# Full pre-norm attention plus top-2 mixture-of-experts layer, hand-synchronised over five engines, with split-precision attention scores and expert-sorted token tiles

A Trainium2 kernel in raw Bass, reviewed for correctness before it was run.

## The reference

~~~python
import numpy as np
import jax
import jax.numpy as jnp
def _softmax(x, axis=-1):
    return jax.nn.softmax(x, axis=axis)
def _gelu(x):
    return jax.nn.gelu(x, approximate=True)
def _silu(x):
    return jax.nn.silu(x)
def _sigmoid(x):
    return jax.nn.sigmoid(x)
def _layernorm(x, axis=-1, eps=1e-05):
    m = jnp.mean(x, axis=axis, keepdims=True)
    v = jnp.var(x, axis=axis, keepdims=True)
    return (x - m) / jnp.sqrt(v + eps)
def _scatter_add(tgt, idx, src, axis=0):
    return tgt.at[idx].add(src)
def _segment_sum(src, seg, n):
    return jax.ops.segment_sum(src, seg, n)
kernel_name = 'mk_seq_preln_d1_jaxref_r8_dae108'
def setup_inputs(seed: int=0):
    np.random.seed(seed)
    _w = jnp.asarray
    def _L0_attn_setup():
        import jax, jax.numpy as jnp
        import numpy as np
        HIDDEN = 512
        HEADS = 32
        D_K = HIDDEN // HEADS
        key = jax.random.key(seed)
        ks = jax.random.split(key, 5)
        scale = 1.0 / np.sqrt(HIDDEN)
        x = jax.random.normal(ks[0], (2, 256, HIDDEN), dtype=jnp.float32)
        w_q = jax.random.uniform(ks[1], (HIDDEN, HIDDEN), jnp.float32, -scale, scale)
        w_k = jax.random.uniform(ks[2], (HIDDEN, HIDDEN), jnp.float32, -scale, scale)
        w_v = jax.random.uniform(ks[3], (HIDDEN, HIDDEN), jnp.float32, -scale, scale)
        w_o = jax.random.uniform(ks[4], (HIDDEN, HIDDEN), jnp.float32, -scale, scale)
        return {'x': x, 'w_q': w_q, 'w_k': w_k, 'w_v': w_v, 'w_o': w_o}
    _L0_attn_in = _L0_attn_setup()
    def _L0_ffn_setup():
        import jax, jax.numpy as jnp
        import numpy as np
        H, F, E, K = (512, 800, 8, 2)
        B, S = (1, 64)
        key = jax.random.key(seed)
        k0, k1, k2, k3, k4 = jax.random.split(key, 5)
        x = jax.random.normal(k0, (B, S, H), dtype=jnp.float32)
        gate_w = jax.random.normal(k1, (E, H), dtype=jnp.float32) * 0.02
        w1 = jax.random.normal(k2, (E, F, H), dtype=jnp.float32) * 0.02
        w3 = jax.random.normal(k3, (E, F, H), dtype=jnp.float32) * 0.02
        w2 = jax.random.normal(k4, (E, H, F), dtype=jnp.float32) * 0.02
        return {'x': x, 'gate_w': gate_w, 'w1': w1, 'w2': w2, 'w3': w3}
    _L0_ffn_in = _L0_ffn_setup()
    _d = {'L0_attn_x': _L0_attn_in['x'], 'L0_attn_w_q': _L0_attn_in['w_q'], 'L0_attn_w_k': _L0_attn_in['w_k'], 'L0_attn_w_v': _L0_attn_in['w_v'], 'L0_attn_w_o': _L0_attn_in['w_o'], 'L0_ffn_gate_w': _L0_ffn_in['gate_w'], 'L0_ffn_w1': _L0_ffn_in['w1'], 'L0_ffn_w2': _L0_ffn_in['w2'], 'L0_ffn_w3': _L0_ffn_in['w3']}
    _x0 = _d['L0_attn_x']
    _d['L0_attn_x'] = jax.random.normal(jax.random.fold_in(jax.random.key(seed), 1), (2, 512, 512), dtype=_x0.dtype)
    del _x0
    return _d
def reference(L0_attn_x, L0_attn_w_q, L0_attn_w_k, L0_attn_w_v, L0_attn_w_o, L0_ffn_gate_w, L0_ffn_w1, L0_ffn_w2, L0_ffn_w3):
    def _L0_attn_ref(x, w_q, w_k, w_v, w_o):
        import jax, jax.numpy as jnp
        import numpy as np
        HIDDEN = 512
        HEADS = 32
        D_K = HIDDEN // HEADS
        B, S, _ = x.shape
        def proj(w):
            y = jnp.einsum('bsd,ed->bse', x, w)
            return y.reshape(B, S, HEADS, D_K).transpose(0, 2, 1, 3)
        q, k, v = (proj(w_q), proj(w_k), proj(w_v))
        scores = jnp.einsum('bhqd,bhkd->bhqk', q, k) / jnp.sqrt(jnp.float32(D_K))
        attn = jax.nn.softmax(scores, axis=-1)
        out = jnp.einsum('bhqk,bhkd->bhqd', attn, v)
        out = out.transpose(0, 2, 1, 3).reshape(B, S, HIDDEN)
        return jnp.einsum('bse,oe->bso', out, w_o)
    def _L0_ffn_ref(x, gate_w, w1, w2, w3):
        import jax, jax.numpy as jnp
        import numpy as np
        H, F, E, K = (512, 800, 8, 2)
        B, S = (1, 64)
        b, s, h = x.shape
        xt = x.reshape(-1, h)
        T = xt.shape[0]
        logits = xt @ gate_w.T
        probs = jax.nn.softmax(logits, axis=-1)
        top_vals, top_idx = jax.lax.top_k(probs, K)
        top_vals = top_vals / jnp.sum(top_vals, axis=-1, keepdims=True)
        w_full = jnp.zeros((T, E), dtype=xt.dtype).at[jnp.arange(T)[:, None], top_idx].add(top_vals)
        h1 = jnp.einsum('th,efh->tef', xt, w1)
        h3 = jnp.einsum('th,efh->tef', xt, w3)
        act = jax.nn.silu(h1) * h3
        expert_out = jnp.einsum('tef,ehf->teh', act, w2)
        y = jnp.einsum('te,teh->th', w_full, expert_out)
        return y.reshape(b, s, h)
    x = L0_attn_x
    x = x + _L0_attn_ref(_layernorm(x, axis=-1), L0_attn_w_q, L0_attn_w_k, L0_attn_w_v, L0_attn_w_o)
    x = x + _L0_ffn_ref(_layernorm(x, axis=-1), L0_ffn_gate_w, L0_ffn_w1, L0_ffn_w2, L0_ffn_w3)
    return x
_drawn_inputs = setup_inputs
def setup_inputs(seed=0):
    import zlib
    import numpy as np
    out = dict(_drawn_inputs(seed))
    spreads = {}
    factors = {'L0_attn_w_q': 5.831,
     'L0_attn_w_k': 4.907,
     'L0_attn_w_v': 3.023,
     'L0_attn_w_o': 3.0,
     'L0_ffn_gate_w': 3.956,
     'L0_ffn_w1': 3.502,
     'L0_ffn_w2': 3.421,
     'L0_ffn_w3': 3.413}
    for name, (base, spread) in spreads.items():
        noise = np.random.default_rng([zlib.crc32(name.encode()), seed]).standard_normal(out[name].shape)
        drawn = base * np.exp(spread * noise) if base else spread * noise
        out[name] = jnp.asarray(drawn.astype(out[name].dtype))
    for name, factor in factors.items():
        out[name] = (out[name] * factor).astype(out[name].dtype)
    return out
~~~

## The kernel

A first version; none has passed the check yet.

The kernel computes the whole layer in one program. It normalises and projects x, runs 32-head attention in 16 groups of four heads, and adds the residual. It then normalises again, routes each token to two of eight experts, sorts tokens into 23 tiles of 128 rows by scatter, runs the gated feed-forward per tile with that tile's weights, and gathers the results back.
Scores use float32r matmuls on stacked high and low parts of q and k, so three products share one pass. The negated row maximum rides along as a 49th contraction row. A ones block beside V yields the softmax sums. Later-phase buffers reuse the SBUF of earlier phases, and explicit semaphores order everything.

~~~python
import concourse.bass as bass
from concourse import mybir
from contextlib import ExitStack
P = 128
B, S, HID = 2, 512, 512
NH, D = 32, 16
T = B * S
NT = T // P
TPB = S // P
HC = HID // P
E, F, TOPK = 8, 800, 2
FH = F // 2
FC = -(-F // P)
FTAIL = F - (FC - 1) * P
GH = 4
NG = B * NH // GH
UNITS = 8
PROD = 3
ROWS = PROD * D
RING = 4
MT = (T * TOPK - E) // P + E
EPS = 1e-5
def moe_layer(nc: bass.Bass, x, wq, wk, wv, wo, gw, w13, w2, w2t, out):
    f32, f32r, bf16 = mybir.dt.float32, mybir.dt.float32r, mybir.dt.bfloat16
    i32, u32 = mybir.dt.int32, mybir.dt.uint32
    ALU, ACT, AX = mybir.AluOpType, mybir.ActivationFunctionType, mybir.AxisListType
    xs_dram = nc.dram_tensor("xs_sorted", [MT * P, HID], f32, kind="Internal").ap()
    ys_dram = nc.dram_tensor("ys_sorted", [MT * P, HID], f32, kind="Internal").ap()
    ctx = ExitStack()
    with ctx:
        def sem(name):
            return ctx.enter_context(nc.semaphore(name))
        def sb(c, name, shape, dt=f32):
            return c.enter_context(nc.sbuf_tensor(name, shape, dt))
        ident = sb(ctx, "ident", [P, P])
        ones_b = sb(ctx, "ones_b", [P, P], bf16)
        before_b = sb(ctx, "before_b", [P, P], bf16)
        stats = sb(ctx, "stats", [P, NT, 6])
        aggr = sb(ctx, "aggr", [P, NT, 2])
        rstd = sb(ctx, "rstd", [P, NT])
        neg_max = sb(ctx, "neg_max", [P, 2, 4 * GH])
        max_rows = sb(ctx, "max_rows", [4 * GH, 2, P], f32r)
        q_hi = sb(ctx, "q_hi", [P, NT, S], f32r)
        q_lo = sb(ctx, "q_lo", [P, NT, S], f32r)
        k_hi = sb(ctx, "k_hi", [P, NT, S], f32r)
        k_lo = sb(ctx, "k_lo", [P, NT, S], f32r)
        o_all = q_hi[:, :, :].bitcast(f32)
        wo_sb = q_lo[:, 0:HC, :].bitcast(f32)
        gathered = [t[:, :, :].bitcast(f32) for t in (k_hi, k_lo)]
        att = ExitStack()
        qs = [sb(att, f"q_stack{r}", [P, 2, S], f32r) for r in range(RING)]
        ks = [sb(att, f"k_stack{r}", [P, 2, S], f32r) for r in range(RING)]
        v_ones = sb(att, "v_ones", [P, NT, NH, 2 * D])
        o_norm = sb(att, "o_norm", [P, 2, S])
        sums = sb(att, "sums", [P, S])
        pro = ExitStack()
        wq_sb = sb(pro, "wq_sb", [P, HC, HID])
        wk_sb = sb(pro, "wk_sb", [P, HC, HID])
        wv_sb = sb(pro, "wv_sb", [P, HC, HID])
        x_sb = sb(pro, "x_sb", [P, NT, HID])
        xn_sb = sb(pro, "xn_sb", [P, TPB, HID])
        xnT = sb(pro, "xnT", [P, HC, T])
        pro.close()
        probs_t = sb(att, "probs_t", [P, 2, GH, TPB, S])
        att.close()
        x1 = sb(ctx, "x1", [P, NT, HID])
        xn2 = sb(ctx, "xn2", [P, NT, HID])
        xn2T = sb(ctx, "xn2T", [P, 2, HC, P])
        gw_sb = sb(ctx, "gw_sb", [P, HC, E])
        w13_sb = [sb(ctx, f"w13_sb{r}", [P, HC, 2 * F]) for r in range(2)]
        w2_sb = [sb(ctx, f"w2_sb{r}", [P, FC, HID]) for r in range(2)]
        xg = sb(ctx, "xg", [P, 2, HID])
        xgT = sb(ctx, "xgT", [P, HC, P])
        gate = sb(ctx, "gate", [P, F])
        act = sb(ctx, "act", [P, F])
        actT = sb(ctx, "actT", [P, FC, P])
        y_sb = sb(ctx, "y_sb", [P, 2, HID])
        e_of = sb(ctx, "e_of", [P, NT, E])
        e_before = sb(ctx, "e_before", [P, E, E])
        tile_of = sb(ctx, "tile_of", [P, MT, E])
        lmax = sb(ctx, "lmax", [P, NT])
        lsh = sb(ctx, "lsh", [P, NT, E])
        pe_ = sb(ctx, "pe_", [P, NT, E])
        psums = sb(ctx, "psums", [P, NT])
        prec = sb(ctx, "prec", [P, NT])
        pr = sb(ctx, "pr", [P, NT, E])
        top = sb(ctx, "top", [P, NT, E])
        top_i = sb(ctx, "top_i", [P, NT, E], u32)
        top_f = sb(ctx, "top_f", [P, NT, E])
        wsum = sb(ctx, "wsum", [P, NT])
        wrec = sb(ctx, "wrec", [P, NT])
        wtok = sb(ctx, "wtok", [P, TOPK, NT])
        pick = sb(ctx, "pick", [P, TOPK, NT, E])
        picks = sb(ctx, "picks", [P, NT, E], bf16)
        n_i = sb(ctx, "n_i", [P, E], i32)
        c_i = sb(ctx, "c_i", [P, E], i32)
        c_f = sb(ctx, "c_f", [P, E])
        c_bef = sb(ctx, "c_bef", [P, E, E])
        first = sb(ctx, "first", [P, E])
        ends = sb(ctx, "ends", [P, E])
        slot_e = sb(ctx, "slot_e", [P, NT, E])
        slot_p = sb(ctx, "slot_p", [P, TOPK, NT, E])
        slot_f = sb(ctx, "slot_f", [P, TOPK, NT])
        slot_i = sb(ctx, "slot_i", [P, TOPK, NT], u32)
        passed = sb(ctx, "passed", [P, MT, E])
        tile_f = sb(ctx, "tile_f", [P, MT])
        tile_i = sb(ctx, "tile_i", [P, MT], i32)
        ps4 = ctx.enter_context(nc.psum_tensor("ps4", [P, 4, 512], f32))
        ps2 = ctx.enter_context(nc.psum_tensor("ps2", [P, 2, 512], f32))
        ps_o = ctx.enter_context(nc.psum_tensor("ps_o", [P, 512], f32))
        ps_m = ctx.enter_context(nc.psum_tensor("ps_m", [P, 512], f32))
        banks = [ps4[:, i, :] for i in range(4)] + [ps2[:, i, :] for i in range(2)] + [ps_o[:, :], ps_m[:, :]]
        NB = len(banks)
        s_x = [sem(f"s_x{b}") for b in range(B)]
        s_wq, s_wk, s_wv, s_wo, s_gw = (sem(n) for n in ("s_wq", "s_wk", "s_wv", "s_wo", "s_gw"))
        s_const = sem("s_const")
        s_dve = sem("s_dve")
        s_var, s_std = sem("s_var"), sem("s_std")
        s_xn = sem("s_xn")
        s_job = sem("s_job")
        s_ja = sem("s_ja")
        s_jd = sem("s_jd")
        s_stack = [sem(f"s_stack{r}") for r in range(RING)]
        s_row = [sem(f"s_row{r}") for r in range(RING)]
        s_sn = sem("s_sn")
        s_mx = sem("s_mx")
        s_mt = sem("s_mt")
        s_mr = sem("s_mr")
        s_st = sem("s_st")
        s_ex = sem("s_ex")
        s_pv = sem("s_pv")
        s_on = sem("s_on")
        s_oc = [sem(f"s_oc{r}") for r in range(2)]
        s_zero = sem("s_zero")
        s_zt = sem("s_zt")
        s_zs = sem("s_zs")
        s_op, s_res, s_xn2, s_t2, s_t2e, s_lg = (sem(n) for n in ("s_op", "s_res", "s_xn2", "s_t2", "s_t2e", "s_lg"))
        s_lsh, s_lex, s_pick, s_rank, s_slot = (sem(n) for n in ("s_lsh", "s_lex", "s_pick", "s_rank", "s_slot"))
        s_scat = sem("s_scat")
        s_w13 = [sem(f"s_w13_{r}") for r in range(2)]
        s_w2 = [sem(f"s_w2_{r}") for r in range(2)]
        s_xg = [sem(f"s_xg{r}") for r in range(2)]
        s_l1, s_l2, s_xt, s_at = (sem(n) for n in ("s_l1", "s_l2", "s_xt", "s_at"))
        s_xe, s_ae, s_ad, s_silu, s_act, s_ye = (sem(n) for n in ("s_xe", "s_ae", "s_ad", "s_silu", "s_act", "s_ye"))
        s_ys = [sem(f"s_ys{r}") for r in range(2)]
        s_g = [sem(f"s_g{n}") for n in range(2)]
        s_half, s_fin, s_out = sem("s_half"), sem("s_fin"), sem("s_out")
        jobs = []
        for b in range(B):
            jobs += [("t", b, i) for i in range(TPB)]
            jobs += [(kind, b, i) for kind in "qk" for i in range(HC)]
            jobs += [("v", b, i) for i in range(TPB)]
        n_of = {j: n for n, j in enumerate(jobs)}
        a_count = [n + 1 for n in range(len(jobs))]
        d_count, c = [], 0
        for j in jobs:
            c += j[0] in "qk"
            d_count.append(c)
        def job_read(eng, n):
            if jobs[n][0] in "qk":
                eng.wait_ge(s_jd, d_count[n])
            eng.wait_ge(s_ja, a_count[n])
        def head_at(g, j):
            return 64 * (j % 2), j // 2
        def scores_at(u2):
            j, qt = divmod(u2, TPB)
            return j, qt, (j % 2) * 8 + (j // 2) * TPB + qt
        block = ctx.enter_context(nc.Block())
        @block.sync
        def _(sp):
            x_t = x.rearrange("(n p) h -> p n h", p=P)
            sp.dma_start(x_sb[:, 0:TPB, :], x_t[:, 0:TPB, :]).then_inc(s_x[0], 16)
            sp.dma_start(wq_sb[:, :, :], wq.rearrange("p (c e) -> p c e", c=HC)).then_inc(s_wq, 16)
            sp.dma_start(wk_sb[:, :, :], wk.rearrange("p (c e) -> p c e", c=HC)).then_inc(s_wk, 16)
            sp.dma_start(x_sb[:, TPB:NT, :], x_t[:, TPB:NT, :]).then_inc(s_x[1], 16)
            sp.dma_start(wv_sb[:, :, :], wv.rearrange("p (c e) -> p c e", c=HC)).then_inc(s_wv, 16)
            sp.wait_ge(s_const, 5)
            for s in range(-3, NG + 1):
                g = s + 3
                if g < NG:
                    b, r = g // 8, g % RING
                    if s >= 1:
                        sp.wait_ge(s_st, UNITS * s)
                    h0, slot = 64 * (g % 2), g // 2
                    last = jobs[n_of[("k", b, (g // 2) % HC)]]
                    sp.wait_ge(s_jd, d_count[n_of[last]])
                    for par in range(2):
                        for part, (qsrc, ksrc) in enumerate(((q_hi, k_hi), (q_lo, k_hi), (q_hi, k_lo))):
                            for p in range(2):
                                lo = h0 + 32 * par + D * p
                                dst = slice(64 * par + D * part, 64 * par + D * (part + 1))
                                sp.dma_start(qs[r][dst, p, :].bitcast(f32), qsrc[lo:lo + D, slot, :].bitcast(f32)).then_inc(s_stack[r], 16)
                                sp.dma_start(ks[r][dst, p, :].bitcast(f32), ksrc[lo:lo + D, slot, :].bitcast(f32)).then_inc(s_stack[r], 16)
                g = s + 2
                if 0 <= g < NG:
                    r = g % RING
                    sp.wait_ge(s_mr, g + 1)
                    for par in range(2):
                        row = 64 * par + ROWS
                        sp.dma_start(qs[r][row:row + 1, :, :].bitcast(f32).rearrange("a p (t c) -> a (p t) c", c=P),
                                     max_rows[8 * par:8 * par + 8, g % 2, :].bitcast(f32)).then_inc(s_row[r], 16)
                g = s - 1
                if g >= 0:
                    sp.wait_ge(s_on, g + 1)
                    for j in range(GH):
                        lo = 64 * (g % 2) + D * j
                        sp.dma_start(o_all[lo:lo + D, g // 2, :],
                                     o_norm[32 * j:32 * j + D, g % 2, :]).then_inc(s_oc[g % 2], 16)
                if g == 8:
                    sp.dma_start(wo_sb, wo.rearrange("p (c e) -> p c e", c=HC)).then_inc(s_wo, 16)
            sp.wait_ge(s_pv, NG)
            sp.wait_ge(s_on, NG)
            sp.dma_start(x1[:, :, :], x_t).then_inc(s_x[0], 16)
            sp.dma_start(gw_sb[:, :, :], gw.rearrange("p (c e) -> p c e", c=HC)).then_inc(s_gw, 16)
            sp.wait_ge(s_slot, 1)
            def loads(i, r):
                e = sp.value_load(tile_i[0:1, bass.ds(i, 1)], min_val=0, max_val=E - 1)
                sp.dma_start(xg[:, r, :], xs_dram[bass.ds(i * P, P), :]).then_inc(s_xg[r], 16)
                sp.dma_start(w13_sb[r][:, :, :].rearrange("p c f -> p (c f)"),
                             w13[bass.ds(e, 1), :, :].rearrange("a p n -> (a p) n")).then_inc(s_w13[r], 16)
                return e
            def loads2(e, r):
                sp.dma_start(w2_sb[r][:, 0:FC - 1, :].rearrange("p c f -> p (c f)"),
                             w2[bass.ds(e, 1), :, :].rearrange("a p n -> (a p) n")).then_inc(s_w2[r], 16)
                sp.dma_start(w2_sb[r][0:FTAIL, FC - 1, :],
                             w2t[bass.ds(e, 1), :, :].rearrange("a p n -> (a p) n")).then_inc(s_w2[r], 16)
            def store(i, r):
                sp.wait_ge(s_ye, i + 1)
                sp.dma_start(ys_dram[bass.ds(i * P, P), :], y_sb[:, r, :]).then_inc(s_ys[r], 16)
            sp.wait_ge(s_scat, 16 * NT * TOPK)
            for i in range(2):
                loads2(loads(i, i), i)
            def step(i, r):
                sp.wait_ge(s_l1, i + 1)
                e = loads(i + 2, r)
                sp.wait_ge(s_l2, i + 1)
                loads2(e, r)
                store(i, r)
            with sp.Fori(0, (MT - 3) // 2) as m:
                step(2 * m, 0)
                step(2 * m + 1, 1)
            i = MT - 3
            step(i, i % 2)
            for i in (MT - 2, MT - 1):
                store(i, i % 2)
            for t in range(NT):
                sp.wait_ge(s_fin, t + 1)
                sp.dma_start(out[t * P:(t + 1) * P, :], x1[:, t, :]).then_inc(s_out, 16)
            sp.wait_ge(s_out, 16 * NT)
        @block.gpsimd
        def _(pool):
            pool.memset(ident[:, :], 0.0).then_inc(s_zero, 1)
            pool.memset(before_b[:, :], 1.0).then_inc(s_zero, 1)
            pool.wait_ge(s_zero, 2)
            pool.affine_select(out=ident[:, :], in_=ident[:, :], compare_op=ALU.not_equal, fill=1.0,
                               base=0, pattern=[[-1, P]], channel_multiplier=1).then_inc(s_const, 1)
            pool.affine_select(out=before_b[:, :], in_=before_b[:, :], compare_op=ALU.is_gt, fill=0.0,
                               base=0, pattern=[[1, P]], channel_multiplier=-1).then_inc(s_const, 1)
            pool.memset(ones_b[:, :], 1.0).then_inc(s_const, 1)
            pool.memset(v_ones[:, :, :, D:2 * D], 1.0).then_inc(s_const, 1)
            for r in range(RING):
                last = pool.memset(ks[r][:, :, :].bitcast(f32), 1.0)
            last.then_inc(s_const, 1)
            pool.wait_ge(s_pv, NG)
            pool.wait_ge(s_on, NG)
            pool.memset(w13_sb[0][:, :, :], 0.0).then_inc(s_zt, 1)
            pool.iota(e_of[:, :, :], pattern=[[0, NT], [1, E]], base=0, channel_multiplier=0,
                      allow_small_or_imprecise_dtypes=True).then_inc(s_const, 1)
            pool.iota(tile_of[:, :, :], pattern=[[1, MT], [0, E]], base=0, channel_multiplier=0,
                      allow_small_or_imprecise_dtypes=True).then_inc(s_const, 1)
            pool.memset(e_before[:, :, :], 1.0).then_inc(s_zt, 1)
            pool.wait_ge(s_zt, 2)
            pool.affine_select(out=e_before[:, :, :], in_=e_before[:, :, :], compare_op=ALU.is_gt, fill=0.0,
                               base=0, pattern=[[1, E], [-1, E]], channel_multiplier=0).then_inc(s_const, 1)
            xs_t = xs_dram.rearrange("(n p) h -> p n h", p=P)
            zeros = w13_sb[0][:, :, :].rearrange("p c f -> p (c f)")
            n0 = 0
            while n0 < MT:
                n = min(12, MT - n0)
                pool.dma_start(xs_t[:, n0:n0 + n, :],
                               zeros[:, 0:n * HID].rearrange("p (n h) -> p n h", n=n)).then_inc(s_zs, 16)
                n0 += n
            pool.wait_ge(s_zs, 16 * 2)
            pool.wait_ge(s_slot, 1)
            for t in range(NT):
                for k in range(TOPK):
                    pool.indirect_dma_start(
                        out=xs_dram[:, :], out_offset=bass.IndirectOffsetOnAxis(ap=slot_i[:, k, t:t + 1], axis=0),
                        in_=xn2[:, t, :], in_offset=None).then_inc(s_scat, 16)
            for r in range(2):
                pool.wait_ge(s_ys[r], 16 * ((MT + 1 - r) // 2))
            for t in range(NT):
                for k in range(TOPK):
                    pool.indirect_dma_start(
                        out=gathered[k][:, t, :], out_offset=None, in_=ys_dram[:, :],
                        in_offset=bass.IndirectOffsetOnAxis(ap=slot_i[:, k, t:t + 1], axis=0)).then_inc(s_g[k], 16)
        @block.tensor
        def _(pe):
            pe.wait_ge(s_const, 5)
            for n, (kind, b, i) in enumerate(jobs):
                if n >= NB:
                    job_read(pe, n - NB)
                o = banks[n % NB]
                if kind == "t":
                    pe.wait_ge(s_xn, b * TPB + i + 1)
                    for c in range(HC):
                        last = pe.transpose(o[:, c * P:(c + 1) * P], xn_sb[:, i, c * P:(c + 1) * P], ident[:, :])
                elif kind in "qk":
                    w = wq_sb if kind == "q" else wk_sb
                    pe.wait_ge(s_wq if kind == "q" else s_wk, 16)
                    pe.wait_ge(s_ja, a_count[n_of[("t", b, TPB - 1)]])
                    for c in range(HC):
                        last = pe.matmul(o, w[:, c, i * P:(i + 1) * P], xnT[:, c, b * S:(b + 1) * S],
                                         start=(c == 0), stop=(c == HC - 1))
                else:
                    pe.wait_ge(s_wv, 16)
                    t0 = b * S + i * P
                    for c in range(HC):
                        last = pe.matmul(o, xnT[:, c, t0:t0 + P], wv_sb[:, c, :],
                                         start=(c == 0), stop=(c == HC - 1))
                last.then_inc(s_job, 1)
            for n in range(len(jobs) - NB, len(jobs)):
                job_read(pe, n)
            def pv(g, half):
                if half == 0 and g >= 1:
                    pe.wait_ge(s_on, g)
                for kc in (2 * half, 2 * half + 1):
                    for j in range(GH):
                        last = pe.matmul(ps_o[32 * j:32 * j + 32, :],
                                         v_ones[:, (g // 8) * TPB + kc, (g % 8) * GH + j, :],
                                         probs_t[:, g % 2, j, kc, :], start=(kc == 0), stop=(kc == TPB - 1),
                                         tile_position=(0, 32 * j))
                if half:
                    last.then_inc(s_pv, 1)
            for s in range(-2, NG + 1):
                ga = s + 2
                if ga < NG:
                    pe.wait_ge(s_stack[ga % RING], 16 * 24 * (ga // RING + 1))
                if 0 <= s < NG:
                    pe.wait_ge(s_row[s % RING], 32 * (s // RING + 1))
                if s >= 1:
                    pe.wait_ge(s_ex, UNITS * s)
                for u in range(UNITS):
                    if 0 <= s < NG:
                        n = s * UNITS + u
                        if n >= 2:
                            pe.wait_ge(s_ex, n - 1)
                        j, kc2 = divmod(u, 2)
                        base, p = head_at(s, j)
                        for c in range(2):
                            kc = 2 * kc2 + c
                            last = pe.matmul(ps4[:, 2 * (n % 2) + c, :],
                                             ks[s % RING][base:base + ROWS + 1, p, kc * P:(kc + 1) * P],
                                             qs[s % RING][base:base + ROWS + 1, p, :], start=True, stop=True)
                        last.then_inc(s_st, 1)
                    if ga < NG:
                        for c in range(2):
                            j, qt, _ = scores_at(2 * u + c)
                            n = ga * 16 + 2 * u + c
                            base, p = head_at(ga, j)
                            if n >= 2:
                                pe.wait_ge(s_mx, n - 1)
                            pe.matmul(ps2[:, n % 2, :], qs[ga % RING][base:base + ROWS, p, qt * P:(qt + 1) * P],
                                      ks[ga % RING][base:base + ROWS, p, :], start=True, stop=True).then_inc(s_sn, 1)
                    if s >= 1 and u in (3, 7):
                        pv(s - 1, u // 4)
                if ga < NG:
                    pe.wait_ge(s_mx, 16 * (ga + 1))
                    if ga >= 1:
                        pe.wait_ge(s_mr, ga)
                    pe.transpose(ps_m[0:4 * GH, 0:P], neg_max[:, ga % 2, :], ident[:, :]).then_inc(s_mt, 1)
            pe.wait_ge(s_wo, 16)
            for r in range(2):
                pe.wait_ge(s_oc[r], 16 * GH * NG // 2)
            for t in range(NT):
                if t >= 4:
                    pe.wait_ge(s_res, t - 3)
                b, qt = divmod(t, TPB)
                for c in range(HC):
                    last = pe.matmul(ps4[:, t % 4, :], o_all[:, b * HC + c, qt * P:(qt + 1) * P], wo_sb[:, c, :],
                                     start=(c == 0), stop=(c == HC - 1))
                last.then_inc(s_op, 1)
            pe.wait_ge(s_gw, 16)
            for t in range(NT):
                pe.wait_ge(s_xn2, t + 1)
                if t >= 2:
                    pe.wait_ge(s_t2e, t - 1)
                for c in range(HC):
                    last = pe.transpose(ps2[:, t % 2, c * P:(c + 1) * P], xn2[:, t, c * P:(c + 1) * P], ident[:, :])
                last.then_inc(s_t2, 1)
                pe.wait_ge(s_t2e, t + 1)
                for c in range(HC):
                    last = pe.matmul(ps_o[:, t * E:(t + 1) * E], xn2T[:, t % 2, c, :], gw_sb[:, c, :],
                                     start=(c == 0), stop=(c == HC - 1))
                last.then_inc(s_lg, 1)
            pe.wait_ge(s_pick, 1)
            pk = picks[:, :, :].rearrange("p t e -> p (t e)")
            for d in range(1, NT):
                pe.matmul(ps_m[:, d * E:NT * E], ones_b[:, :], pk[:, 0:(NT - d) * E],
                          start=(d == 1), stop=False, skip_group_check=True)
            pe.matmul(ps_m[:, 0:NT * E], before_b[:, :], pk, start=False, stop=True, skip_group_check=True)
            for t in range(NT):
                last = pe.matmul(ps2[:, 0, 0:E], ones_b[:, :], pk[:, t * E:(t + 1) * E],
                                 start=(t == 0), stop=(t == NT - 1))
            last.then_inc(s_rank, 1)
            def rows_in(i, r, n):
                pe.wait_ge(s_xg[r], 16 * n)
                if not (isinstance(i, int) and i == 0):
                    pe.wait_ge(s_xe, i)
                for c in range(HC):
                    last = pe.transpose(ps_m[:, c * P:(c + 1) * P], xg[:, r, c * P:(c + 1) * P], ident[:, :])
                last.then_inc(s_xt, 1)
            def up(i, r, n):
                pe.wait_ge(s_w13[r], 16 * n)
                pe.wait_ge(s_xe, i + 1)
                if not (isinstance(i, int) and i == 0):
                    pe.wait_ge(s_act, i)
                for q in range(4):
                    for c in range(HC):
                        last = pe.matmul(ps4[:, q, 0:FH], xgT[:, c, :], w13_sb[r][:, c, q * FH:(q + 1) * FH],
                                         start=(c == 0), stop=(c == HC - 1))
                return last
            def down(i, r, n):
                pe.wait_ge(s_w2[r], 32 * n)
                pe.wait_ge(s_ae, i + 1)
                pe.wait_ge(s_ad, i + 1)
                if not (isinstance(i, int) and i == 0):
                    pe.wait_ge(s_ye, i)
                for c in range(FC):
                    k = P if c < FC - 1 else FTAIL
                    last = pe.matmul(ps_o[:, :], actT[0:k, c, :], w2_sb[r][0:k, c, :],
                                     start=(c == 0), stop=(c == FC - 1))
                last.then_inc(s_l2, 1)
            def inner_t(i):
                pe.wait_ge(s_act, i + 1)
                for c in range(FC):
                    k = P if c < FC - 1 else FTAIL
                    last = pe.transpose(ps2[0:k, c // 4, (c % 4) * P:(c % 4 + 1) * P],
                                        act[:, c * P:c * P + k], ident[:, :])
                last.then_inc(s_at, 1)
            def step(i, r, n, first=False, more=True):
                up(i, r, n).then_inc(s_l1, 1)
                if more:
                    rows_in(i + 1, 1 - r, n + r)
                if not first:
                    down(i - 1, 1 - r, n - 1 + r)
                inner_t(i)
            rows_in(0, 0, 1)
            step(0, 0, 1, first=True)
            with pe.Fori(0, (MT - 3) // 2) as m:
                step(2 * m + 1, 1, m + 1)
                step(2 * m + 2, 0, m + 2)
            step(MT - 2, (MT - 2) % 2, (MT - 2) // 2 + 1)
            step(MT - 1, (MT - 1) % 2, (MT - 1) // 2 + 1, more=False)
            down(MT - 1, (MT - 1) % 2, (MT - 1) // 2 + 1)
        @block.scalar
        def _(a):
            def root(n, t0):
                a.wait_ge(s_var, n)
                a.activation(rstd[:, t0:t0 + TPB], rstd[:, t0:t0 + TPB], ACT.Sqrt).then_inc(s_std, 1)
            for b in range(B):
                root(b + 1, b * TPB)
            for n, (kind, b, i) in enumerate(jobs):
                o = banks[n % NB]
                a.wait_ge(s_job, n + 1)
                if kind == "t":
                    t0 = b * S + i * P
                    a.activation(xnT[:, :, t0:t0 + P], o.rearrange("p (c t) -> p c t", c=HC), ACT.Copy).then_inc(s_ja, 1)
                elif kind == "v":
                    a.activation(v_ones[:, b * TPB + i, :, 0:D], o.rearrange("p (h d) -> p h d", d=D),
                                 ACT.Copy).then_inc(s_ja, 1)
                else:
                    hi = q_hi if kind == "q" else k_hi
                    a.activation(hi[:, b * HC + i, :], o, ACT.Copy).then_inc(s_ja, 1)
            for s in range(-2, NG + 1):
                if 0 <= s < NG:
                    if s >= 2:
                        a.wait_ge(s_pv, s - 1)
                    for u in range(UNITS):
                        n = s * UNITS + u
                        a.wait_ge(s_st, n + 1)
                        j, kc2 = divmod(u, 2)
                        a.activation(probs_t[:, s % 2, j, 2 * kc2:2 * kc2 + 2, :],
                                     ps4[:, 2 * (n % 2):2 * (n % 2) + 2, :], ACT.Exp, scale=D ** -0.5).then_inc(s_ex, 1)
                ga = s + 2
                if ga < NG:
                    a.wait_ge(s_mt, ga + 1)
                    if ga >= 2:
                        a.wait_ge(s_row[(ga - 2) % RING], 32 * ((ga - 2) // RING + 1))
                    a.activation(max_rows[:, ga % 2, :], ps_m[0:4 * GH, 0:P], ACT.Copy).then_inc(s_mr, 1)
            for t in range(NT):
                if t % TPB == 0:
                    root(B + t // TPB + 1, t)
                a.wait_ge(s_t2, t + 1)
                if t >= 2:
                    a.wait_ge(s_lg, t - 1)
                a.activation(xn2T[:, t % 2, :, :], ps2[:, t % 2, :].rearrange("p (c t) -> p c t", c=HC),
                             ACT.Copy).then_inc(s_t2e, 1)
            a.wait_ge(s_lsh, 1)
            a.activation(pe_[:, :, :], lsh[:, :, :], ACT.Exp).then_inc(s_lex, 1)
            def silu(i):
                a.wait_ge(s_l1, i + 1)
                if not (isinstance(i, int) and i == 0):
                    a.wait_ge(s_act, i)
                a.activation(gate[:, :].rearrange("p (h f) -> p h f", h=2), ps4[:, 0:2, 0:FH],
                             ACT.Silu).then_inc(s_silu, 1)
            def y_out(i, r, turn):
                a.wait_ge(s_l2, i + 1)
                if turn is not None:
                    a.wait_ge(s_ys[r], 16 * turn)
                a.activation(y_sb[:, r, :], ps_o[:, :], ACT.Copy).then_inc(s_ye, 1)
            def inner_out(i):
                a.wait_ge(s_at, i + 1)
                a.activation(actT[:, 0:4, :], ps2[:, 0, :].rearrange("p (c t) -> p c t", c=4), ACT.Copy).then_inc(s_ae, 1)
            silu(0)
            inner_out(0)
            silu(1)
            y_out(0, 0, None)
            inner_out(1)
            silu(2)
            y_out(1, 1, None)
            inner_out(2)
            with a.Fori(0, (MT - 3) // 2) as m:
                silu(2 * m + 3)
                y_out(2 * m + 2, 0, m + 1)
                inner_out(2 * m + 3)
                silu(2 * m + 4)
                y_out(2 * m + 3, 1, m + 1)
                inner_out(2 * m + 4)
            y_out(MT - 1, 0, (MT - 1) // 2)
        @block.vector
        def _(v):
            chain, norms = [0], [0]
            def link(ins):
                chain[0] += 1
                ins.then_inc(s_dve, 1)
                v.wait_ge(s_dve, chain[0])
            def norm(src, dst, t0, n, done, free):
                for t in range(t0, t0 + n):
                    ins = v.bn_stats(stats[:, t, :], src[:, t, :])
                link(ins)
                for t in range(t0, t0 + n):
                    ins = v.bn_aggr(aggr[:, t, :], stats[:, t, :])
                link(ins)
                v.tensor_scalar(rstd[:, t0:t0 + n], aggr[:, t0:t0 + n, 1], EPS, None, ALU.add).then_inc(s_var, 1)
                norms[0] += 1
                v.wait_ge(s_std, norms[0])
                link(v.reciprocal(rstd[:, t0:t0 + n], rstd[:, t0:t0 + n]))
                if free is not None:
                    v.wait_ge(s_job, free)
                for k in range(n):
                    t = t0 + k
                    v.tensor_scalar(dst(t), src[:, t, :], aggr[:, t, 0:1], rstd[:, t:t + 1],
                                    ALU.subtract, ALU.mult).then_inc(done, 1)
            for b in range(B):
                v.wait_ge(s_x[b], 16)
                norm(x_sb, lambda t: xn_sb[:, t % TPB, :], b * TPB, TPB, s_xn, n_of[("t", 0, TPB - 1)] + 1 if b else None)
            for n, (kind, b, i) in enumerate(jobs):
                if kind in "qk":
                    hi, lo = (q_hi, q_lo) if kind == "q" else (k_hi, k_lo)
                    v.wait_ge(s_ja, a_count[n])
                    v.tensor_tensor(lo[:, b * HC + i, :], banks[n % NB], hi[:, b * HC + i, :].bitcast(f32),
                                    ALU.subtract).then_inc(s_jd, 1)
            for s in range(-2, NG + 1):
                ga = s + 2
                if ga < NG:
                    if ga >= 2:
                        v.wait_ge(s_mt, ga - 1)
                    for u2 in range(16):
                        _, _, col = scores_at(u2)
                        n = ga * 16 + u2
                        v.wait_ge(s_sn, n + 1)
                        v.tensor_reduce(neg_max[:, ga % 2, col:col + 1], ps2[:, n % 2, :], AX.X, ALU.max,
                                        negate=True).then_inc(s_mx, 1)
                g = s - 1
                if g >= 0:
                    v.wait_ge(s_pv, g + 1)
                    if g >= 2:
                        v.wait_ge(s_oc[g % 2], 16 * GH * (g // 2))
                    link(v.stream_shuffle(sums[:, :], ps_o[:, :], [D] * 32))
                    link(v.reciprocal(sums[:, :], sums[:, :]))
                    v.tensor_tensor(o_norm[:, g % 2, :], ps_o[:, :], sums[:, :], ALU.mult).then_inc(s_on, 1)
            v.wait_ge(s_x[0], 32)
            for t in range(NT):
                v.wait_ge(s_op, t + 1)
                ins = v.tensor_tensor(x1[:, t, :], ps4[:, t % 4, :], x1[:, t, :], ALU.add).then_inc(s_res, 1)
                if t % TPB == TPB - 1:
                    v.wait_ge(s_res, t + 1)
                    norm(x1, lambda t: xn2[:, t, :], t + 1 - TPB, TPB, s_xn2, None)
            v.wait_ge(s_lg, NT)
            v.wait_ge(s_const, 8)
            lg = ps_o[:, 0:NT * E].rearrange("p (t e) -> p t e", e=E)
            wide = lambda a: a.unsqueeze(2).broadcast_to([P, NT, E])
            link(v.tensor_reduce(lmax[:, :], lg, AX.X, ALU.max))
            v.tensor_tensor(lsh[:, :, :], lg, wide(lmax[:, :]), ALU.subtract).then_inc(s_lsh, 1)
            v.wait_ge(s_lex, 1)
            link(v.tensor_reduce(psums[:, :], pe_[:, :, :], AX.X, ALU.add))
            link(v.reciprocal(prec[:, :], psums[:, :]))
            link(v.tensor_tensor(pr[:, :, :], pe_[:, :, :], wide(prec[:, :]), ALU.mult))
            for t in range(NT):
                ins = v.max(top[:, t, :], pr[:, t, :])
            link(ins)
            for t in range(NT):
                ins = v.max_index(top_i[:, t, :], top[:, t, :], pr[:, t, :])
            link(ins)
            v.tensor_reduce(wsum[:, :], top[:, :, 0:TOPK], AX.X, ALU.add)
            link(v.tensor_copy(top_f[:, :, :], top_i[:, :, :]))
            v.reciprocal(wrec[:, :], wsum[:, :])
            for k in range(TOPK):
                ins = v.tensor_tensor(pick[:, k, :, :], e_of[:, :, :], wide(top_f[:, :, k]), ALU.is_equal)
            link(ins)
            v.tensor_tensor(picks[:, :, :], pick[:, 0, :, :], pick[:, 1, :, :], ALU.add).then_inc(s_pick, 1)
            for k in range(TOPK):
                v.tensor_tensor(wtok[:, k, :], top[:, :, k], wrec[:, :], ALU.mult)
            v.wait_ge(s_rank, 1)
            link(v.tensor_scalar(n_i[:, :], ps2[:, 0, 0:E], float(P - 1), None, ALU.add))
            link(v.tensor_scalar(c_i[:, :], n_i[:, :], 7, None, ALU.arith_shift_right))
            link(v.tensor_copy(c_f[:, :], c_i[:, :]))
            link(v.tensor_tensor(c_bef[:, :, :], e_before[:, :, :],
                                 c_f[:, :].unsqueeze(1).broadcast_to([P, E, E]), ALU.mult))
            link(v.tensor_reduce(first[:, :], c_bef[:, :, :], AX.X, ALU.add))
            v.scalar_tensor_tensor(slot_e[:, :, :], first[:, :].unsqueeze(1).broadcast_to([P, NT, E]), float(P),
                                   ps_m[:, 0:NT * E].rearrange("p (t e) -> p t e", e=E), ALU.mult, ALU.add)
            link(v.tensor_tensor(ends[:, :], first[:, :], c_f[:, :], ALU.add))
            for k in range(TOPK):
                v.tensor_tensor(slot_p[:, k, :, :], pick[:, k, :, :], slot_e[:, :, :], ALU.mult)
            link(v.tensor_tensor(passed[:, :, :], ends[:, :].unsqueeze(1).broadcast_to([P, MT, E]),
                                 tile_of[:, :, :], ALU.is_le))
            v.tensor_reduce(slot_f[:, :, :], slot_p[:, :, :, :], AX.X, ALU.add)
            link(v.tensor_reduce(tile_f[:, :], passed[:, :, :], AX.X, ALU.add))
            v.tensor_copy(slot_i[:, :, :], slot_f[:, :, :])
            v.tensor_scalar(tile_i[:, :], tile_f[:, :], float(E - 1), None, ALU.min).then_inc(s_slot, 1)
            def rows_t(i):
                v.wait_ge(s_xt, i + 1)
                v.tensor_copy(xgT[:, :, :].rearrange("p c t -> p (c t)"), ps_m[:, :]).then_inc(s_xe, 1)
            def gated(i):
                v.wait_ge(s_silu, i + 1)
                if not (isinstance(i, int) and i == 0):
                    v.wait_ge(s_at, i)
                v.tensor_tensor(act[:, :].rearrange("p (h f) -> p h f", h=2), gate[:, :].rearrange("p (h f) -> p h f", h=2),
                                ps4[:, 2:4, 0:FH], ALU.mult).then_inc(s_act, 1)
            def inner_out(i):
                v.wait_ge(s_at, i + 1)
                v.tensor_copy(actT[:, 4:6, :].rearrange("p c t -> p (c t)"), ps2[:, 1, 0:2 * P])
                v.tensor_copy(actT[0:FTAIL, FC - 1, :], ps2[0:FTAIL, 1, 2 * P:3 * P]).then_inc(s_ad, 1)
            rows_t(0)
            gated(0)
            rows_t(1)
            inner_out(0)
            with v.Fori(1, MT - 1) as i:
                gated(i)
                rows_t(i + 1)
                inner_out(i)
            gated(MT - 1)
            inner_out(MT - 1)
            v.wait_ge(s_g[0], 16 * NT)
            v.wait_ge(s_g[1], 16 * NT)
            for t in range(NT):
                v.scalar_tensor_tensor(x1[:, t, :], gathered[0][:, t, :], wtok[:, 0, t:t + 1], x1[:, t, :],
                                       ALU.mult, ALU.add).then_inc(s_half, 1)
                v.wait_ge(s_half, t + 1)
                v.scalar_tensor_tensor(x1[:, t, :], gathered[1][:, t, :], wtok[:, 1, t:t + 1], x1[:, t, :],
                                       ALU.mult, ALU.add).then_inc(s_fin, 1)
def kernel(L0_attn_x, L0_attn_w_q, L0_attn_w_k, L0_attn_w_v, L0_attn_w_o,
           L0_ffn_gate_w, L0_ffn_w1, L0_ffn_w2, L0_ffn_w3):
    import numpy as np
    import concourse.bacc as bacc
    from concourse.bass_utils import run_bass_kernel_spmd
    def rows_first(w_t):
        r, n = w_t.shape
        return np.ascontiguousarray(w_t.reshape(r // P, P, n).transpose(1, 0, 2).reshape(P, -1))
    order = np.array([(4 * g + 2 * p + par) * D + d
                      for g in range(NH // GH) for par in range(2) for p in range(2) for d in range(D)])
    w1, w2, w3 = (np.asarray(w) for w in (L0_ffn_w1, L0_ffn_w2, L0_ffn_w3))
    w13 = np.concatenate([w1, w3], axis=1).transpose(0, 2, 1)
    w13 = np.ascontiguousarray(w13.reshape(E, HC, P, 2 * F).transpose(0, 2, 1, 3).reshape(E, P, -1))
    w2_t = w2.transpose(0, 2, 1)
    main = (FC - 1) * P
    w2_main = np.ascontiguousarray(
        w2_t[:, :main, :].reshape(E, FC - 1, P, HID).transpose(0, 2, 1, 3).reshape(E, P, -1))
    arrays = {
        "x": np.asarray(L0_attn_x).reshape(T, HID),
        "wq": rows_first(np.asarray(L0_attn_w_q).T[:, order]),
        "wk": rows_first(np.asarray(L0_attn_w_k).T[:, order]),
        "wv": rows_first(np.asarray(L0_attn_w_v).T),
        "wo": rows_first(np.asarray(L0_attn_w_o).T),
        "gw": rows_first(np.asarray(L0_ffn_gate_w).T),
        "w13": w13,
        "w2": w2_main,
        "w2t": np.ascontiguousarray(w2_t[:, main:, :]),
    }
    nc = bacc.Bacc("TRN2", target_bir_lowering=False, num_devices=1)
    args = [nc.dram_tensor(k, a.shape, mybir.dt.from_np(a.dtype), kind="ExternalInput").ap() for k, a in arrays.items()]
    args.append(nc.dram_tensor("out", (T, HID), mybir.dt.float32, kind="ExternalOutput").ap())
    moe_layer(nc, *args)
    r = run_bass_kernel_spmd(nc, [arrays], core_ids=[0])
    return r.results[0]["out"].reshape(B, S, HID)
~~~

## The check

The check is the build for the chip, then a run in the instruction-level simulator with its race detector on. The run must end, and the outputs must be finite and agree with the reference within bounds. The ways it can end:

A. it passes
B. a data race: two accesses to the same memory (SBUF, PSUM or DRAM) that nothing orders, a PSUM bank conflict among them
C. a semaphore race: a wait that different increments can meet, or an increment or clear that is not ordered with a wait and can change what the wait sees
D. deadlock or hang: instructions wait on each other for ever, whether the build finds the cycle, the simulator stops, or the run times out
E. NaN or inf turns up in an output or on the way
F. wrong values: finite, but they differ from the reference by more than the check allows
G. a read of memory that was never written or still holds another tile's data, or an access out of bounds
H. the build refuses the kernel: no space, an operand or instruction that the hardware rules do not allow, or a check of the builder such as low-precision accumulation
I. the chip stops the program with an error

## The review, before the run

**Space.** The persistent part is 68,000 bytes per partition. Attention adds 71,680, and `probs_t` exactly replaces the 65,536 of the prologue, giving 205,216. The expert phase reaches about 210,976. The Trainium skill's SBUF page gives about 208 KiB usable (212,992), so it fits with roughly 2 KB spare. PSUM uses exactly eight banks. There are 71 named semaphores.

**Aliasing.**
- `probs_t` covers `x_sb`, the weights and `xnT`. ACT first writes it after `s_st`, which PE raises only after waiting in `job_read` for every job bank to be read.
- `x1`, `xn2` and `w13_sb` cover the stacks, `v_ones` and `probs_t`. SP and Pool both wait `s_pv >= NG` and `s_on >= NG`.
- `o_all` reuses `q_hi`. Group g writes only its own 64 partitions of slot `g//2`, and its stack reads finished before `s_on`.
- `wo_sb` takes `q_lo` slots 0–3 at `g == 8`, after groups 0–7 were consumed.
- `gathered` takes `k_hi` and `k_lo` long after their last reads.

**Prologue.** There are 32 jobs over 8 banks. `job_read(pe, n - NB)` waits for ACT and, for q and k, for DVE. `xn_sb` is reused only after `s_job >= 4`. Both `root` calls precede ACT's jobs, but DVE's second variance needs no job and its later wait needs only PE, so there is no cycle.

**Attention counts.**
- Each stack is 24 DMAs, matching `16 * 24 * (ga // RING + 1)`. Slot reuse waits `s_st >= UNITS * s`, which covers group g−4.
- Row DMAs are two per group, matching 32.
- `s_mx >= n - 1`, `s_ex >= n - 1`, `s_mt >= ga - 1` and `s_mr >= ga` each free the right buffer.
- `max_rows` waits for the row DMA of `ga - 2`.
- SP issues stack s+3 before blocking on `s_mr` and `s_on`, so PE always has its next group.
- The four open PV groups in `ps_o` sit in different quadrants, so their `start` flags do not disturb one another.

**Layout.** `order` puts head 4g+2p+par at 64g+32par+16p, agreeing with `lo` and `head_at`. Maximum column `par*8 + p*4 + qt` matches the row DMA's `(p t) c` order. `stream_shuffle` takes lane 16 of each quadrant, which holds the sum.

**Routing.** The rank matmuls start with d = 1 on columns 8–63. That clears the bank's written bits, so `before_b` overwrites columns 0–7 and adds elsewhere, as the skill's PSUM page describes. The earlier reader of `ps_m` is ordered through `s_row`. MT = 15 + 8 = 23 covers the worst rounding. Padding rows are zeroed by DMAs of 12 and 11 tiles. Same-engine DVE reads after writes are closed by `link`.

**Expert loop.**
- SP steps 0–20 load tiles 2–22. Stores per parity are 12 and 11, matching Pool's waits.
- PE's n is always i//2+1. `s_w2` rises 32 per tile.
- `y_sb` reuse waits `16 * turn` with turn = i//2.
- `xg` and `w13_sb` are freed by `s_l1`, `w2_sb` by `s_l2`, `ps4` by `s_act`, `ps_m` by `s_xe`, `ps_o` by `s_ye`.
- `ps2` is safe because `down(i - 1)` waits `s_ae` and `s_ad` before `inner_t(i)`. ACT reads bank 0 while DVE reads bank 1.
- ACT runs silu(i), y_out(i−1), inner_out(i), and PE runs up(i), rows_in(i+1), down(i−1), inner_t(i). No cycle arises. The 32-row tail is sliced everywhere.

**Numerics.** Only lo·lo is dropped. Rounding the maximum cancels because the sums use the same exponentials. Router logits are plain fp32, so a flipped expert needs a near tie.

**Least trust.** The float32r stack is the weakest place. It is filled by DMAs bitcast to f32, and the row DMA pairs a [1, 8, 128] destination with an [8, 128] source, so a builder rule could object there. The values were rounded to float32r by ACT or DVE first, the element counts agree, and the equal dtypes avoid a cast on SP. After that come the concurrent indirect scatters, whose rows are distinct.

Chances: A 71%, B 6%, C 3%, D 3%, E 2%, F 5%, G 2%, H 7%, I 1%.

Forecast: A.

## The result

The version passed the check.

## Why

The run shows only that the build, the race detector and the output comparison accepted this version. The reasons below are traced from the code. The named slips are not run.

**Score stack.** Each group sends 24 DMAs to `s_stack[r]`, and PE waits for all of them with `16 * 24 * (ga // RING + 1)`. A slot is refilled for group s+3 only after `sp.wait_ge(s_st, UNITS * s)`. That covers group s−1, the slot's previous holder.

The 49th row of `ks` is the 1.0 that Pool's memset left there. No DMA writes it, because parts 0 to 2 fill rows 0 to 47. The memset precedes the DMAs through `sp.wait_ge(s_const, 5)`. The `s_jd` wait before each stack orders it a second time, because PE starts no job before its own `pe.wait_ge(s_const, 5)`. With 4 in both waits, nothing would order the memsets of `ks` before the first stacks.

The unwritten rows 49 to 63 of `qs` are never read, since the operand ends at `base + ROWS + 1`. The maximum matmuls read 48 rows, so they do not overlap the row DMA into row 48.

**Progress of SP.** In step s, SP issues stack s+3 before it waits `s_mr` for group s+2 and `s_on` for group s−1. PE's step s+1 needs stack s+3. If that stack were issued after those waits, PE would stall longer. Row s+2 is issued before the wait for group s−1 and is first needed in PE's step s+2.

**PSUM rank bank.** With d = 1 the start flag covers columns 8 to 63 but clears the written bits of the whole bank. Later shifts add. The `before_b` matmul overwrites columns 0 to 7 and adds elsewhere. With `start=False` on every matmul, the bits left by the earlier transposes and projection matmuls in this bank would make the sums depend on old contents. A start flag on `before_b` would discard the counts of earlier token tiles.

**Reused SBUF.** `x1` and `w13_sb[0]` lie over the stacks and `v_ones`. Their first writers, SP and Pool, wait `s_pv` and `s_on` at NG. `w13_sb[1]` covers `o_norm`. Its load follows `s_scat`, which follows PE's waits on both `s_oc` through the routing chain. The zeros in `w13_sb[0]` are read by two DMAs, and Pool waits `16 * 2` before it scatters.

**Expert loop.** MT is 23.

- SP runs steps 0 to 20, so tiles 2 to 22 are loaded there. Parity 0 stores 12 tiles and parity 1 stores 11, which Pool's `16 * ((MT + 1 - r) // 2)` expects.
- PE runs step 0, twenty looped steps, then 21 and 22. The expressions `n + r` and `n - 1 + r` give tile//2 + 1 for the neighbouring tiles. A plain `n` in `rows_in` would let an odd step transpose stale rows.
- `rows_in(i + 1)` follows `up(i)`, so `xgT` is overwritten only after its readers.
- `down(i - 1)` waits `s_ae` and `s_ad`, and it precedes `inner_t(i)`. This protects both `ps2` and `actT`.

**Numbers.** The stack computes hi·hi + lo·hi + hi·lo and drops only lo·lo. A rounded maximum cancels, because the ones columns sum the same exponentials. The tile bound holds: the rounded-up tile counts sum to at most (2048 + 8·127)/128, which floors to 23.

**What is not settled.** No run leaves a wait out, so it is not shown which waits are needed and which are covered by others. The error margin is not printed. Routing near ties was exercised only on the inputs used.

## On a chip

A simulator pass does not settle the chip's accuracy: the Trainium skill's ScalarE page measures errors of up to 165 ULP for `Exp` and 58 for `Sqrt` on inputs in [1, 2), and nothing shown says whether the simulator reproduces them. How float32r matmuls round on the chip, and the real timing of the many DMAs in flight, are likewise left open, since no chip run is shown.

## The review in hindsight

The forecast was right. What decided it was the trip-by-trip counting: 24 DMAs per stack, 12 and 11 stores, n equal to i//2+1, and PE's step order set against ACT's and SP's. Together with the aliasing list, this covered the loop counts and most of the reused buffers.

Two places were thinner than they read. The review checks the order of the maximum's row DMA, but it never says where the matching ones in `ks` come from or what orders that memset before the stack DMAs. The answer is `sp.wait_ge(s_const, 5)`, and PE's own `pe.wait_ge(s_const, 5)` gives the same order again through `s_jd`.

"Same-engine DVE reads after writes are closed by `link`" is also too broad. The in-place residual uses `s_res` and `s_half`, the variance goes through `s_std`, and `slot_e` is covered only because the later `ends` instruction is linked. The conclusion stands, but those lines needed quoting.

The doubt about the bitcast DMAs and the reshaped row DMA was reasonable. The build accepted both.

## What to carry to other kernels

When several DMAs share one semaphore, wait only for the full total of a generation, and, as here, start the next generation after something that followed that wait. In a software-pipelined loop, write out each engine's tile numbers for the prologue, the looped trips and the tail, then check every wait's count against them by parity. Where accumulating matmuls over different columns of one PSUM bank are open together, put the start flag only on the first one issued in each quadrant of that bank, because it clears the written bits of the whole bank in the quadrants it writes.
